# A change to a kernel

A Trainium2 kernel in raw Bass. Each change is traced through the code before it is run; then its result is given, and at the end why.

## The inputs

From the reference program:

~~~python
kernel_name = 'mk_xattn_seq_d4_seqx_r8_c7eb1f'
~~~

The reference program's inputs, by name, type and shape:

~~~text
x: float32 [4, 256, 256]
ctx_2048: float32 [4, 256, 256]
mask_BxS2_ik0: int32 [4, 256]
mask_1x1xSxS2_fc1: float32 [1, 1, 256, 256]
mask_Bx1xSxS2_ff1: float32 [4, 1, 256, 256]
mask_Bx1xSxS2_ff0: float32 [4, 1, 256, 256]
L0_xattn_q_w: float32 [256, 256]
L0_xattn_q_b: float32 [256]
L0_xattn_kv_w: float32 [256, 512]
L0_xattn_kv_b: float32 [512]
L0_xattn_out_w: float32 [256, 256]
L0_xattn_out_b: float32 [256]
L0_xattn_postnorm_w: float32 [256]
L0_xattn_mlp_w1: float32 [256, 1024]
L0_xattn_mlp_b1: float32 [1024]
L0_xattn_mlp_w2: float32 [1024, 256]
L0_xattn_mlp_b2: float32 [256]
L1_xattn_ln1_scale: float32 [256]
L1_xattn_ln1_offset: float32 [256]
L1_xattn_wq1: float32 [256, 2048]
L1_xattn_bq1: float32 [2048]
L1_xattn_wk1: float32 [256, 2048]
L1_xattn_bk1: float32 [2048]
L1_xattn_wv1: float32 [256, 2048]
L1_xattn_bv1: float32 [2048]
L1_xattn_wo1: float32 [2048, 256]
L1_xattn_bo1: float32 [256]
L1_xattn_bias_k1: float32 [1, 1, 16, 128]
L1_xattn_bias_v1: float32 [1, 1, 16, 128]
L1_xattn_ln2_scale: float32 [256]
L1_xattn_ln2_offset: float32 [256]
L1_xattn_wq2: float32 [256, 2048]
L1_xattn_bq2: float32 [2048]
L1_xattn_wk2: float32 [256, 2048]
L1_xattn_bk2: float32 [2048]
L1_xattn_wv2: float32 [256, 2048]
L1_xattn_bv2: float32 [2048]
L1_xattn_wo2: float32 [2048, 256]
L1_xattn_bo2: float32 [256]
L1_xattn_bias_k2: float32 [1, 1, 16, 128]
L1_xattn_bias_v2: float32 [1, 1, 16, 128]
L1_xattn_ln_mlp_scale: float32 [256]
L1_xattn_ln_mlp_offset: float32 [256]
L1_xattn_w_fc1: float32 [256, 1024]
L1_xattn_b_fc1: float32 [1024]
L1_xattn_w_fc2: float32 [1024, 256]
L1_xattn_b_fc2: float32 [256]
L2_xattn_ln1_s: float32 [256]
L2_xattn_ln1_b: float32 [256]
L2_xattn_w_qkv: float32 [256, 768]
L2_xattn_b_qkv: float32 [768]
L2_xattn_w_ao: float32 [256, 256]
L2_xattn_b_ao: float32 [256]
L2_xattn_ln2_s: float32 [256]
L2_xattn_ln2_b: float32 [256]
L2_xattn_w_q: float32 [256, 256]
L2_xattn_b_q: float32 [256]
L2_xattn_w_kv: float32 [256, 512]
L2_xattn_b_kv: float32 [512]
L2_xattn_w_co: float32 [256, 256]
L2_xattn_b_co: float32 [256]
L2_xattn_ln3_s: float32 [256]
L2_xattn_ln3_b: float32 [256]
L2_xattn_w1: float32 [256, 1024]
L2_xattn_b1: float32 [1024]
L2_xattn_w2: float32 [1024, 256]
L2_xattn_b2: float32 [256]
L3_xattn_Wq: float32 [256, 256]
L3_xattn_bq: float32 [256]
L3_xattn_Wk: float32 [256, 64]
L3_xattn_bk: float32 [64]
L3_xattn_Wv: float32 [256, 64]
L3_xattn_bv: float32 [64]
L3_xattn_Wo: float32 [256, 256]
L3_xattn_bo: float32 [256]
L3_xattn_gamma: float32 [256]
L3_xattn_beta: float32 [256]
~~~

## The kernel

This version passes the check below. Parts that the changes do not touch are left out, as marked.

~~~python
from contextlib import ExitStack
import concourse.bass as bass
from concourse import mybir
ALU = mybir.AluOpType
ACT = mybir.ActivationFunctionType
AX = mybir.AxisListType
F32 = mybir.dt.float32
I32 = mybir.dt.int32
P = 128
B = 4
T = 256
D = 256
KT = D // P
QT = T // P
F = 4 * D
FT = F // P
QUAD = 4
# ... lines 18 to 27 left out
KQ_BANK, T_BANK, PV_BANK, V_BANK, Y_BANK = 2, 4, 6, 7, [3, 5]
# ... lines 29 to 40 left out
    def at(self, name, turn, k=0):
        return turn * self.per[name] + (self.base[name] + k)
# ... lines 43 to 47 left out
        self.before, self.norm = before, norm
        self.qcol, self.kcol = "q" + name, "k" + name
class Small:
    def __init__(self, name, parts, kv=KT, res=2, kinds="mult", scale=1.0, turn_lag=4, copy_lag=4,
                 vector_copies=(), host=None):
        self.name, self.parts, self.kv, self.res, self.kinds, self.scale = name, parts, kv, res, kinds, scale
        self.vector_copies, self.turn_lag, self.copy_lag, self.host = vector_copies, turn_lag, copy_lag, host
        self.dh = SLOT // res
# ... lines 56 to 58 left out
        self.units = QUAD * self.vqs
        self.count = len(parts) * self.units
        self.tiles = 2 * len(parts)
        self.ktiles = 2 if res == 2 else 1
        self.vw = 256 if res == 2 else 64
        self.uses = self._bank_uses()
# ... lines 65 to 73 left out
    def y_slot(self, p):
        return self.tile_slot(2 * p + 1) + 4
    def norm_slot(self, p):
        return self.y_slot(p) + 6
    def after(self, slot):
        return slot - 1 if self.kinds == "mult" else slot | (QUAD - 1)
    def invert_slot(self, tile):
        return (tile + 1) * self.units // 2 + (1 if self.kinds == "mult" else 3)
    def last_slot(self):
        return self.norm_slot(len(self.parts) - 1) | (QUAD - 1)
    def loads(self):
        return ["q"] + [f"k{i}" for i in range(2 if self.kv == 4 else 1)] + [f"v{i}" for i in range(self.kv // 2)]
    def projected(self, slot):
        p, s = divmod(slot, self.units)
# ... lines 88 to 94 stand in the diff
        for slot in range(self.last_slot() + 1):
            out += [("n", p) for p in self.normed(slot)]
            out += [("y", p) for p in range(len(self.parts)) if self.y_slot(p) == slot]
            out += self.projected(slot)
        return out
    def use(self, what, p):
        return self.uses.index((what, p))
# ... lines 102 to 115 stand in the diff
        mine = sum(self.by_vector(x) == self.by_vector(u) for x in range(u + 1))
        return ("a_toutv" if self.by_vector(u) else "a_tout"), mine
SMALL = [
    Small("0", [Part("0", b, "v0", "o0", 0, False, None, "l0") for b in range(B)], kv=4, kinds="add", scale=1.0 / 16,
# ... lines 120 to 126 left out
NORMS = dict(
    l0=("rms", 1e-6, "post", None, "v"), l11=("ln", 1e-5, "ln1s", "ln1o", "s"), l12=("ln", 1e-5, "ln2s", "ln2o", "s"),
    l1m=("ln", 1e-5, "lnms", "lnmo", "s"), l21=("ln", 1e-5, "l2s1", "l2b1", "s"),
    l22=("ln", 1e-5, "l2s2", "l2b2", "s"), l23=("ln", 1e-5, "l2s3", "l2b3", "s"), l3t=("raw", 0.0, None, None, "s"),
    l3=("last", 1e-6, None, None, None))
# ... lines 132 to 134 left out
def build(nc, a):
    ctx = ExitStack()
    with ctx:
# ... lines 138 to 140 left out
        def sem(name):
            if name not in sems:
                sems[name] = ctx.enter_context(nc.semaphore(name))
            return sems[name]
        bank = [ctx.enter_context(nc.psum_tensor(f"bank{i}", [P, 512], F32)) for i in range(8)]
        x_rows = sb("x_rows", [P, B * QT, D])
        y_rows = sb("y_rows", [P, B * QT, D])
# ... lines 148 to 151 left out
        marks = {2: sb("marks2", [P, 2]), 4: sb("marks4", [P, 4])}
# ... lines 153 to 159 left out
        g_qkv = [sb("g_qkv", [P, 3, KT, H1 * P])]
# ... lines 161 to 166 left out
        q_res = sb("q_res", [P, 2, 8, T])
# ... lines 168 to 175 left out
        recips = sb("recips", [P, 2, QT, P])
        recip = sb("recip", [P, QT, 16])
# ... lines 178 to 186 left out
        v1 = flat[:, 4 * K1:4 * K1 + 2048].rearrange("p (u t d) -> p u t d", u=2, t=QT)
        pT1 = pT[:, 0:2, :].rearrange("p h (t q) -> p h t q", t=QT)
# ... lines 189 to 194 stand in the diff
        h1T = pT[:, 0:4, :].rearrange("p a (t q) -> p (a t) q", t=2)
        bn = sb("bn", [P, QT, 6])
# ... lines 197 to 199 left out
        def col(name, i):
            return cols[:, COL_AT[name] + i:COL_AT[name] + i + 1]
# ... lines 202 to 213 left out
        def small_stage(c):
            units, tiles, copies = c.count, c.tiles, sum(c.by_vector(u) for u in range(c.count))
# ... lines 216 to 222 stand in the diff
        def norm_stage(name):
            kind, by = NORMS[name][0], NORMS[name][4]
            n = B * (kind != "raw")
            return stage(1, dict(l_bn=n, l_aggr=n, l_ms=B * (kind == "rms"), l_eps=n, l_rstd=n, l_z=n,
                                 l_t=B * (kind != "last"), l_hs=B * (by == "s"), l_hv=B * (by == "v"),
# ... lines 228 to 236 left out
        S = {}
# ... lines 238 to 247 left out
        def end(st, name, turns=1):
            return S[st].base[name] + turns * S[st].per[name]
        def added(eng, st, b):
            eng.wait_ge(sem("r_add"), ADDED.index((st, b)) + 1)
        def rows_turned(eng, name, b):
            s = "l_h" + NORMS[name][4]
            eng.wait_ge(sem(s), S[name].at(s, 0, b + 1))
        block = ctx.enter_context(nc.Block())
        @block.sync
        def _(sp):
            def load(dst, src, name):
                sp.dma_start(dst, src).then_inc(sem(name), 16)
# ... lines 260 to 278 left out
            def group_weights(j, g):
                bs, side = S[f"b1{j}"], g % 2
                before, n = (bs, g - 1) if g >= 2 else (S["b11"], G1 - 1 + g) if j == 2 else (None, 0)
                if before:
                    sp.wait_ge(sem("b_kqp"), before.at("b_kqp", 0, n * HEADS // G1))
                    sp.wait_ge(sem("b_vp"), before.at("b_vp", 0, n * 2 * B))
                load(g_qkv[side][:, :, :, :], a[f"g{j}"][g], f"c_qkv{side}")
                if before:
                    sp.wait_ge(sem("b_v"), before.at("b_v", 0, n * 2 * B))
                load(g_bv[:, side, :], a[f"gbv{j}"][g].to_broadcast([P, H1 * P]), f"c_bv{side}")
                if before:
                    sp.wait_ge(sem("b_yh"), before.at("b_yh", 0, n * HEADS // G1))
                    sp.wait_ge(sem("c_key"), before.at("c_key", 0, n))
# ... lines 292 to 299 left out
            sp.wait_ge(sem("a_scores"), end("a0", "a_scores"))
            group_weights(1, 1)
            sp.wait_ge(sem("m_y"), end("m0", "m_y", B))
# ... lines 303 to 305 left out
            sp.wait_ge(sem("a_yout"), end("a0", "a_yout"))
# ... lines 307 to 309 left out
            a2, a3, n2, n3 = S["a2"], S["a3"], SMALL[1].units, SMALL[2].units
# ... lines 311 to 330 left out
        def _(pe):
            mm = nc.tensor.matmul
            def turn_rows(name, b, out):
                if NORMS[name][0] == "raw":
                    pe.wait_ge(sem("m_out"), S["m2"].at("m_out", b, 1))
                else:
                    pe.wait_ge(sem("l_z"), S[name].at("l_z", 0, b + 1))
                src = x_rows if NORMS[name][0] == "raw" else z
# ... lines 339 to 342 left out
                last.then_inc(sem("l_t"), 1)
            def attention(c):
                st = S["a" + c.name]
                def keys(p, k, t):
                    x = c.parts[p]
                    src = hT if x.self_kv or t >= QT else ctxT
                    return src[:, x.b, k, t % QT * P:(t % QT + 1) * P]
# ... lines 350 to 357 left out
                def project(what, p, n):
# ... lines 359 to 374 left out
                    elif what[0] == "k":
# ... lines 376 to 378 left out
                        src = [ctxT, hT][n] if c.kv == 4 else hT if x.self_kv else ctxT
                        if i < c.ktiles:
# ... lines 381 to 383 left out
                            if i == c.ktiles - 1 and c.kv != 4:
                                last.then_inc(sem("a_proj"), 1)
# ... lines 386 to 389 left out
                    if n == 1 and (what[0] != "k" or c.kv == 4):
                        last.then_inc(sem("a_proj"), 1)
                def scores(first):
# ... lines 393 to 395 left out
                    for part in range(QT // c.halves):
                        for u in range(first, first + QUAD):
# ... lines 398 to 403 left out
                            if part == QT // c.halves - 1:
                                last.then_inc(sem("a_scores"), 1)
# ... lines 406 to 416 left out
                def times_v(vq):
# ... lines 418 to 422 left out
                    if vq % c.vqs == 0:
                        pe.wait_ge(sem("a_pout"), st.at("a_pout", 0, c.evacuated(c.loads()[-1], vq // c.vqs)[1]))
                    if first == 0 and tile > 0:
                        pe.wait_ge(sem("a_oout"), st.at("a_oout", 0, tile))
# ... lines 427 to 438 left out
                def reciprocals(tile):
                    pe.wait_ge(sem("a_recip"), st.at("a_recip", 0, tile + 1))
# ... lines 441 to 443 left out
                    last.then_inc(sem("a_rt"), 1)
                def outputs(p, q):
                    if q == 0:
                        free(c.use("y", p))
                        pe.wait_ge(sem("a_oout"), st.at("a_oout", 0, 2 * p + 2))
# ... lines 449 to 452 left out
                    if q == 1:
                        last.then_inc(sem("a_proj"), 1)
                def slot(s):
                    if s < c.count and s % QUAD == 0:
# ... lines 457 to 468 stand in the diff
                        turn_rows(name, b, bank[7])
                    for vq in range(c.count // QUAD):
# ... lines 471 to 477 left out
                    for p in range(len(c.parts)):
                        for q in range(QT):
                            if c.y_slot(p) + q == s:
                                outputs(p, q)
# ... lines 482 to 492 stand in the diff
                    for f in range(FT + 2):
                        if b == 0 and after:
                            for s in {1: [2, 3], 2: [4, 5, 6], 4: [7, 8, 9, 10, 11],
                                      8: range(12, c.last_slot() - c.count + 1)}.get(f, []):
                                after(c.count + s)
                        elif b == 0 and f == 8:
                            turn_rows(before, B - 1, bank[7])
                        elif b >= 1 and f == NORM_AT:
                            if b == 1:
                                rows_turned(pe, before, B - 1)
# ... lines 503 to 508 stand in the diff
                            pe.wait_ge(sem("m_gelu"), st.since("m_gelu", b, f - 3))
                            if b == 0 and f == 2 and n == 1:
                                pe.wait_ge(sem("b_yout"), end("b12", "b_yout"))
                            if b == 0 and f == 0 and n != 1:
                                pe.wait_ge(sem("a_max"), end("a" + c.name, "a_max"))
# ... lines 514 to 517 left out
                        if f >= 2:
                            if f == 2:
                                pe.wait_ge(sem("m_out"), st.at("m_out", b))
                                if b == 0 and n != 1:
                                    for name in ("a_tout", "a_toutv"):
                                        pe.wait_ge(sem(name), end("a" + c.name, name))
# ... lines 524 to 528 left out
            def wide(j, before, own):
# ... lines 530 to 548 left out
                def values(u, t):
                    g, b = divmod(u, B)
                    if u % B == 0:
                        weights("c_qkv", g, 16)
                    pe.wait_ge(sem("b_v"), st.at("b_v", 0, 2 * u + t))
                    for k in range(KT):
                        last = mm(bank[V_BANK][:, :], ctxT[:, b, k, t * P:(t + 1) * P], g_qkv[g % 2][:, 2, k, :],
                                  start=(k == 0), stop=(k == KT - 1))
                    last.then_inc(sem("b_vp"), 1)
# ... lines 558 to 571 left out
                def times_v(n):
# ... lines 573 to 576 left out
                    pe.wait_ge(sem("b_oout"), st.at("b_oout", 0, n))
# ... lines 578 to 581 left out
                def project(n):
                    u, h = divmod(n, H1)
                    g, b = divmod(u, B)
                    if n % (B * H1) == 0:
                        weights("c_o", g, 32)
                    if h == 0:
                        pe.wait_ge(sem("b_yout"), st.at("b_yout", 0, u))
                    pe.wait_ge(sem("b_oout"), st.at("b_oout", 0, n + 1))
                    with_key = h == H1 - 1 and g == G1 - 1
                    for q in range(QT):
                        last = mm(bank[Y_BANK[q]][:, 0:D], oT1[:, n % H1, q * P:(q + 1) * P], g_o[g % 2][:, h, :],
                                  start=(h == 0), stop=(h == H1 - 1 and not with_key))
                    if with_key:
                        pe.wait_ge(sem("d_tout"), st.at("d_tout", 0, b + 1))
                        pe.wait_ge(sem("c_keyout"), st.at("c_keyout", 0, G1))
                        for q in range(QT):
                            last = mm(bank[Y_BANK[q]][:, 0:D], p_keyT[:, b, q * P:(q + 1) * P], key_out[:, :],
                                      start=False, stop=True)
                    last.then_inc(sem("b_yh"), 1)
# ... lines 601 to 614 left out
                if j == 1:
                    pe.wait_ge(sem("m_gelu"), end("m0", "m_gelu", B))
# ... lines 617 to 624 left out
                if j == 1:
                    pe.wait_ge(sem("m_out"), end("m0", "m_out", B))
                for n in range(HEADS):
# ... lines 628 to 656 left out
                    if h == H1 - 1 and u > UNITS - B:
# ... lines 658 to 661 left out
                        turn_rows(own, u - (UNITS - B) - 1, bank[V_BANK])
                rows_turned(pe, own, B - 2)
                learned_weights(B - 1)
# ... lines 665 to 693 stand in the diff
        def _(act):
            def take_rows(name, b, src):
                kind, eps, scale, offset, by = NORMS[name]
                act.wait_ge(sem("l_t"), S[name].at("l_t", 0, b + 1))
                for k in range(KT):
                    last = nc.scalar.activation(hT[:, b, k, :], src[:, k * T:(k + 1) * T], ACT.Identity,
# ... lines 700 to 714 stand in the diff
                        for i in range(c.ktiles):
# ... lines 716 to 727 stand in the diff
                        last = nc.scalar.activation(s, s, ACT.Exp, bias=negmax[:, u % PROBS, k:k + 1], scale=-1.0,
                                                    accum_out=sums[:, tile % 2, q, j * c.res + r:j * c.res + r + 1])
                    last.then_inc(sem("a_exp"), 1)
                def turned(u):
                    act.wait_ge(sem("a_t"), st.at("a_t", 0, u + 1))
# ... lines 733 to 741 stand in the diff
                    if slot < c.count:
                        exps(slot)
                    ahead = slot - 1 + c.turn_lag - c.copy_lag
                    for p in [p for x in range(ahead if slot else 0, ahead + 1) for p in c.normed(x)]:
                        name, b = (c.host, B - 1) if p < 0 else (c.parts[p].norm, c.parts[p].b)
# ... lines 747 to 755 stand in the diff
                    for f in range(FT):
                        act.wait_ge(sem("m_h"), st.at("m_h", b, f + 1))
                        nc.scalar.activation(h1T[:, f, :], bank[f % 4][:, 0:T], gelu,
                                             bias=col(f"b1{n}", f)).then_inc(sem("m_gelu"), 1)
                        if b >= 1 and f == NORM_AT + 1:
# ... lines 761 to 766 stand in the diff
                def kq(n):
                    u, h = divmod(n, H1)
# ... lines 769 to 772 left out
                    src = bank[KQ_BANK]
# ... lines 774 to 777 left out
                def exps(n):
# ... lines 779 to 781 left out
                    for q in range(QT):
                        last = nc.scalar.activation(probs1[:, n % 2, q, :], bank[q][:, 0:K1], ACT.Exp,
                                                    bias=stats1[:, n % 2, 1, q:q + 1], scale=scale,
# ... lines 785 to 798 left out
                for n in range(HEADS):
# ... lines 800 to 809 left out
                    if h == H1 - 1 and u > UNITS - B:
                        take_rows(own, u - (UNITS - B) - 1, bank[V_BANK])
                learned_weights(B - 1)
            act.wait_ge(sem("s_first"), 80)
            attention(SMALL[0])
# ... lines 815 to 823 stand in the diff
        @block.vector
        def _(dve):
            v = nc.vector
            def row_stats(name, b, src):
# ... lines 828 to 840 left out
                if kind == "rms":
                    v.tensor_tensor(ms[:, at], mv[:, at, 0], mv[:, at, 0], ALU.mult).then_inc(sem("l_ms"), 1)
# ... lines 843 to 847 left out
            def norm_rows(name, b, src):
                kind = NORMS[name][0]
                st = S[name]
                if kind == "raw":
                    return
                if kind == "last":
                    for q in range(b * QT, (b + 1) * QT):
                        last = v.scalar_tensor_tensor(z[:, q, :], src[:, q, :], mv[:, q, 0:1], row("gamma"),
                                                      ALU.subtract, ALU.mult)
                    last.then_inc(sem("l_z"), 1)
                dve.wait_ge(sem("l_rstd"), st.at("l_rstd", 0, b + 1))
                if kind == "last":
                    dve.wait_ge(sem("l_z"), st.at("l_z", 0, b + 1))
                for q in range(b * QT, (b + 1) * QT):
                    if kind == "rms":
                        last = v.tensor_scalar(z[:, q, :], src[:, q, :], rstd[:, q:q + 1], None, ALU.mult)
                    elif kind == "ln":
                        last = v.tensor_scalar(z[:, q, :], src[:, q, :], mv[:, q, 0:1], rstd[:, q:q + 1],
                                               ALU.subtract, ALU.mult)
                    else:
                        last = v.scalar_tensor_tensor(z[:, q, :], z[:, q, :], rstd[:, q:q + 1], row("beta"),
                                                      ALU.mult, ALU.add)
                last.then_inc(sem("l_out" if kind == "last" else "l_z"), 1)
            def take_rows(name, b, src):
                kind, eps, scale, offset, by = NORMS[name]
                dve.wait_ge(sem("l_t"), S[name].at("l_t", 0, b + 1))
# ... lines 874 to 882 stand in the diff
                    if p >= 2:
                        dve.wait_ge(sem("a_scores"), st.at("a_scores", 0, (p - 1) * c.units))
                    src = bank[c.bank_of(m)]
                    for i in range(KT):
                        for r in range(c.res):
                            last = v.tensor_scalar(q_res[:, p % 2, i * c.res + r, :], src[:, i * T:(i + 1) * T],
                                                   col(c.parts[p].qcol, i), marks[c.res][:, r:r + 1], ALU.add, ALU.mult)
                    last.then_inc(sem("a_pout"), 1)
                def values(what, p):
                    m = c.use(what, p)
                    dve.wait_ge(sem("a_proj"), st.at("a_proj", 0, c.proj(what, p)))
                    if p >= 2:
                        dve.wait_ge(sem("a_pv"), st.at("a_pv", 0, (p - 1) * c.vqs))
                    t = 2 * int(what[1])
                    n, d = c.vw // SLOT, c.dh
                    to = v_two if c.res == 2 else v_four
                    src = bank[c.bank_of(m)][:, :].rearrange("p (t w) -> p t w", t=2)[:, :, 0:c.vw]
                    src = src.rearrange("p t (s r d) -> p t s r d", s=n, r=c.res)
                    add = row(c.parts[p].vrow)[:, 0:c.vw].rearrange("p (s r d) -> p s r d", s=n, r=c.res)
                    for r in range(c.res):
                        for x in range(2):
# ... lines 904 to 909 stand in the diff
                def mask_count(p):
                    return max(p - 2, 1) if c.name == "2" else p + 1
                def times_mask(u):
# ... lines 913 to 915 left out
                    dve.wait_ge(sem("a_scores"), st.at("a_scores", 0, u + 1))
                    if u >= PROBS:
                        dve.wait_ge(sem("a_t"), st.at("a_t", 0, u - PROBS + 1))
                    v.tensor_tensor(probs[:, u % PROBS, :], bank[u % QUAD][:, :],
                                    mask_m[:, mask_side(p), :], ALU.mult).then_inc(sem("a_masked"), 1)
                def maxima(u):
# ... lines 922 to 924 left out
                    else:
                        if u % c.units == 0:
                            dve.wait_ge(sem("a_mask"), st.at("a_mask", 0, mask_count(p)))
                        dve.wait_ge(sem("a_scores"), st.at("a_scores", 0, u + 1))
# ... lines 929 to 931 left out
                    src = out if c.kinds == "mult" else bank[u % QUAD][:, :]
# ... lines 933 to 941 left out
                        dve.wait_ge(sem("a_pv"), st.at("a_pv", 0, (u - TURNED) // QUAD + 1))
                    v.tensor_copy(pT[:, u % TURNED, :], bank[4 + u % 2][:, :]).then_inc(sem("a_toutv"), 1)
# ... lines 944 to 950 stand in the diff
                    for q in range(QT):
                        last = v.tensor_copy(recips[:, tile % 2, q, :].rearrange("p (n d) -> p n d", d=c.dh),
                                             recip[:, q, 0:n].rearrange("p (n o) -> p n o", o=1)
                                             .to_broadcast([P, n, c.dh]))
                    last.then_inc(sem("a_recip"), 1)
                def outputs(tile):
                    dve.wait_ge(sem("a_rt"), st.at("a_rt", 0, tile + 1))
                    v.tensor_copy(recipT[:, :], bank[6][:, T:2 * T]).then_inc(sem("a_rout"), 1)
                    if tile >= 4:
                        dve.wait_ge(sem("a_proj"), st.at("a_proj", 0, c.proj("y", tile // 2 - 2)))
                    dve.wait_ge(sem("a_rout"), st.at("a_rout", 0, tile + 1))
                    v.tensor_tensor(oT[:, tile // 2 % 2, tile % 2, :], bank[6][:, 0:T], recipT[:, :], ALU.mult)\
                        .then_inc(sem("a_oout"), 1)
                def add_outputs(p):
                    x = c.parts[p]
                    added(dve, "a" + x.name, x.b)
                    dve.wait_ge(sem("a_proj"), st.at("a_proj", 0, c.proj("y", p)))
                    yb = dst[:, both(x.b), :]
                    v.tensor_tensor(yb, bank[7][:, :].rearrange("p (q d) -> p q d", q=QT), yb, ALU.add)\
                        .then_inc(sem("a_yout"), 1)
# ... lines 971 to 990 stand in the diff
                    if 0 <= slot - c.copy_lag < c.count and c.by_vector(slot - c.copy_lag):
                        turned(slot - c.copy_lag)
                    for tile in range(c.tiles):
                        if c.invert_slot(tile) == slot:
                            invert(tile)
                        if c.after(c.tile_slot(tile)) == slot:
                            outputs(tile)
                    for p, x in enumerate(c.parts):
                        if c.after(c.y_slot(p) + 1) == slot:
                            add_outputs(p)
                        if c.after(c.y_slot(p) + 1) + 2 == slot:
                            norm_rows(x.norm, x.b, dst)
                        if c.after(c.norm_slot(p)) == slot and NORMS[x.norm][4] == "v":
# ... lines 1004 to 1020 stand in the diff
                        xq = x_rows[:, b * QT + q, :]
                        last = v.tensor_tensor(xq, bank[4 + q][:, 0:D], xq, ALU.add)
                    last.then_inc(sem("m_out"), 1)
                    if NORMS[own][0] != "raw":
                        dve.wait_ge(sem("m_out"), st.at("m_out", b, 1))
                        row_stats(own, b, x_rows)
            def wide(j, before, own):
                st = S[f"b1{j}"]
                scale = P ** -0.5
                def values(u, t):
                    g = u // B
                    dve.wait_ge(sem("b_vp"), st.at("b_vp", 0, 2 * u + t + 1))
                    if u % B == 0 and t == 0:
                        dve.wait_ge(sem(f"c_bv{g % 2}"), st.at(f"c_bv{g % 2}", 0, 16 * (g // 2 + 1)))
                    if u >= 2:
                        dve.wait_ge(sem("b_pv"), st.at("b_pv", 0, (u - 1) * H1))
                    src = bank[V_BANK]
                    v.tensor_tensor(v1[:, u % 2, t, :], src[:, :], g_bv[:, g % 2, :], ALU.add).then_inc(sem("b_v"), 1)
                def maxima(n):
# ... lines 1040 to 1044 left out
                    v.tensor_scalar(stats1[:, n % 2, 1, :], stats1[:, n % 2, 0, :], -scale, None,
                                    ALU.mult).then_inc(sem("b_negmax"), 1)
# ... lines 1047 to 1060 left out
                def outputs(n):
# ... lines 1062 to 1064 left out
                    v.tensor_copy(oT1[:, n % H1, :], bank[PV_BANK][:, 0:T]).then_inc(sem("b_oout"), 1)
# ... lines 1066 to 1108 left out
            dve.wait_ge(sem("s_zero"), 1)
            attention(SMALL[0])
# ... lines 1111 to 1120 stand in the diff
            nc.gpsimd.memset(half[:, :], -0.5).then_inc(sem("s_half"), 1)
            pool.wait_ge(sem("s_half"), 1)
            nc.gpsimd.memset(v_two[:, :, :, :, :], 0.0)
            nc.gpsimd.memset(v_four[:, :, :, :, :], 0.0).then_inc(sem("s_zero"), 1)
            def first_mask(b):
                if b >= 2:
                    pool.wait_ge(sem("a_max"), S["a0"].at("a_max", 0, (b - 1) * SMALL[0].units))
                nc.gpsimd.tensor_scalar(mask_a[:, b % 2, 0:T], mask_i[:, b, :], 0.0, BIG, ALU.is_equal, ALU.mult)\
                    .then_inc(sem("a_mask"), 1)
            def additive(c, what, b):
                st, side = S["a" + c.name], 0 if what == "2" else (b + 1) % 2
                if what == "2":
                    pool.wait_ge(sem("s_m2"), 16)
                else:
                    pool.wait_ge(sem(f"a_maskin{side}"), st.at(f"a_maskin{side}", 0, 16 * (b // 2 + 1)))
                to, of = mask_a[:, side, :], mask_m[:, side, :]
                if c.kinds == "mult":
                    ins = nc.gpsimd.tensor_scalar(to, of, -1.0, 10000.0 / c.scale, ALU.add, ALU.mult)
                else:
                    ins = nc.gpsimd.tensor_scalar(to, of, 1.0 / c.scale, 0.0, ALU.mult, ALU.add)
                ins.then_inc(sem("a_mask"), 1)
            def bias(orow, b, dst=x_rows):
                nc.gpsimd.tensor_tensor(dst[:, both(b), :], x_rows[:, both(b), :], row2(orow),
                                        ALU.add).then_inc(sem("r_add"), 1)
            def power(name, b):
                pool.wait_ge(sem("l_eps"), S[name].at("l_eps", 0, b + 1))
                nc.gpsimd.tensor_tensor(rstd[:, both(b)], ms[:, both(b)], half[:, :], ALU.pow).then_inc(sem("l_rstd"), 1)
            def power_and_bias(name, b, orow):
                power(name, b)
                pool.wait_ge(sem("l_z"), S[name].at("l_z", 0, b + 1))
                bias(orow, b)
# ... lines 1152 to 1160 left out
            pool.wait_ge(sem("s_rows"), 16)
# ... lines 1162 to 1168 left out
            for b in range(B):
                power_and_bias("l11", b, "o1")
            for b in range(B):
# ... lines 1172 to 1201 stand in the diff
        return w.reshape(w.shape[0] // P, P, w.shape[1]).transpose(1, 0, 2)
    def turned(x):
        return x.reshape(B, T, KT, P).transpose(0, 3, 2, 1)
# ... lines 1205 to 1241 left out
    for j in (1, 2):
# ... lines 1243 to 1246 left out
        kv = np.zeros((G1, P, H1, heads), np.float32)
# ... lines 1248 to 1253 left out
    cols = dict(q0=L0["q_b"], k0=kvb0[:, 0], b10=L0["mlp_b1"], post=L0["postnorm_w"], ln1s=L1["ln1_scale"],
# ... lines 1255 to 1257 left out
                b12=L2["b1"], q3=bq3, k3=np.concatenate([bk3, bk3]), bq1=L1["bq1"], bk1=L1["bk1"],
# ... lines 1259 to 1278 left out
~~~

## The check

Each version is built for the chip and then run in the instruction-level simulator with its race detector on. The run must end, and the outputs must be finite and agree with the reference within bounds. A version can fail by a data race, a semaphore race, a deadlock, NaN or inf, wrong values, a read of memory that it has not written, or a refusal by the build. The simulator fills memory that was never written with NaN and refuses most reads of bytes that still belong to an earlier tile. The race detector takes semaphore waits and drains, with what follows from them, as order. Queue order serves between TensorE's matmuls and transposes, except in the row-tile case below; on another engine it does not order a compute instruction's write after an earlier compute instruction's read, whatever the distance. It also counts as data races, when nothing orders them, two engines on one PSUM bank and 32-partition quadrant, reads included; two matmuls from different row tiles of one tiling mode into one bank and quadrant; and two Pool instructions in which different Q7 cores both read or both write the same 16 partitions, the cores being counted from each operand's start partition. A wait on an engine's compute instruction covers its earlier compute instructions. Most reads of SBUF or PSUM bytes last written under another tensor's name are refused, padding included.

## Change 1, to the kernel above

~~~diff
--- before.py
+++ after.py
@@ -88,7 +88,7 @@
         at = [3, 6, 13] if self.kinds == "mult" else [2, 6, 14] if len(self.loads()) == 3 else [2, 6, 14, 22, 26]
         return [(n, p + 1) for n, x in zip(self.loads(), at) if x == s and p + 1 < len(self.parts)]
     def normed(self, slot):
-        got = [-1] if slot == 0 and self.host else []
+        got = [-1] if slot == 10 and self.host else []
         return got + [p for p, x in enumerate(self.parts) if x.norm != "l3" and self.norm_slot(p) == slot]
     def _bank_uses(self):
         out = [(n, 0) for n in self.loads()]
@@ -102,14 +102,18 @@
     def proj(self, what, p):
         return sum(w != "n" for w, _ in self.uses[:self.use(what, p) + 1])
     def bank_of(self, m):
-        return [7, 6, 4, 5, 7][m] if m < len(self.loads()) else 7
+        return ([6, 7, 6] if self.host else [7, 6, 4, 5, 7])[m] if m < len(self.loads()) else 7
     def before(self, m):
         same = [x for x in range(m) if self.bank_of(x) == self.bank_of(m)]
         return self.uses[same[-1]] if same else None
     def evacuated(self, what, p):
-        by_scalar = what[0] == "k"
-        mine = sum(w != "n" and (w[0] == "k") == by_scalar for w, _ in self.uses[:self.use(what, p) + 1])
+        by_scalar = self.by_scalar(what, p)
+        mine = sum(w != "n" and self.by_scalar(w, x) == by_scalar for w, x in self.uses[:self.use(what, p) + 1])
         return ("a_kout" if by_scalar else "a_pout"), mine
+    def by_scalar(self, what, p):
+        return what[0] == "k" or self.spread(what, p)
+    def spread(self, what, p):
+        return what == "q" and p >= 1 and self.host is not None
     def by_vector(self, u):
         return u % 8 in self.vector_copies
     def copied(self, u):
@@ -189,6 +193,8 @@
         p_keyT = pT[0:G1 * H1, 2:4, :].rearrange("p a (h q) -> p (a h) q", h=2)
         oT1 = pT[:, 8:10, :].rearrange("p a (h q) -> p (a h) q", h=2)
         qT1 = pT[:, 10, :].rearrange("p (h q) -> p h q", h=2)
+        q_all = g_qkv[0][:, :, :, :].rearrange("p w k d -> p (w k d)")[:, 0:2 * KT * T]
+        q_all = q_all.rearrange("p (x i t) -> p x i t", x=2, i=KT)
         stats1 = sb("stats1", [P, 2, 4, QT])
         p_key = sb("p_key", [P, B * QT, G1 * H1])
         key_out = sb("key_out", [G1 * H1, D])
@@ -216,7 +222,9 @@
             uses = [w for w, _ in c.uses if w != "n"]
             return stage(1, dict(
                 a_maskin0=0 if c.name == "0" else 32, a_maskin1=0 if c.name == "0" else 32, a_mask=5 if c.name == "2" else B,
-                a_proj=len(uses), a_kout=sum(w[0] == "k" for w in uses), a_pout=sum(w[0] != "k" for w in uses), a_scores=units,
+                a_proj=len(uses), a_kout=sum(w != "n" and c.by_scalar(w, p) for w, p in c.uses),
+                a_pout=sum(w != "n" and not c.by_scalar(w, p) for w, p in c.uses), a_scores=units,
+                a_spread=len(c.parts) - 1 if c.host else 0,
                 a_masked=units if c.kinds == "mult" else 0, a_max=units, a_exp=units, a_t=units,
                 a_tout=units - copies, a_toutv=copies, a_pv=units // QUAD, a_inv=tiles, a_recip=tiles, a_rt=tiles,
                 a_rout=tiles, a_oout=tiles, a_yout=len(c.parts)))
@@ -457,12 +465,17 @@
                         if s % c.units == 0:
                             p, n = s // c.units, [w for w in c.loads() if w[0] == "k"][-1]
                             pe.wait_ge(sem("a_kout"), st.at("a_kout", 0, c.evacuated(n, p)[1]))
-                            pe.wait_ge(sem("a_pout"), st.at("a_pout", 0, c.evacuated("q", p)[1]))
+                            if c.spread("q", p):
+                                pe.wait_ge(sem("a_spread"), st.at("a_spread", 0, p))
+                            else:
+                                pe.wait_ge(sem("a_pout"), st.at("a_pout", 0, c.evacuated("q", p)[1]))
                         scores(s)
                     if s == c.turn_lag:
                         pe.wait_ge(sem("a_pout"), st.at("a_pout", 0, c.evacuated(c.loads()[-1], 0)[1]))
                         if c.name == "0":
                             pe.wait_ge(sem("s_const"), 64)
+                        else:
+                            pe.wait_ge(sem("m_out"), end("m1" if c.name == "2" else "m2", "m_out", B))
                     for p in c.normed(s):
                         free(c.use("n", p))
                         name, b = (c.host, B - 1) if p < 0 else (c.parts[p].norm, c.parts[p].b)
@@ -482,11 +495,12 @@
                     for n in range(2):
                         for what, p in c.projected(s - n) if s >= n else []:
                             project(what, p, n)
-                for what in c.loads():
-                    project(what, 0, 0)
-                    project(what, 0, 1)
-                return slot
-            def mlp(n, before, own, after=None, c=None):
+                if c.name == "0":
+                    for what in c.loads():
+                        project(what, 0, 0)
+                        project(what, 0, 1)
+                return slot, project
+            def mlp(n, before, own, after=None, c=None, project=None):
                 st = S[f"m{n}"]
                 pe.wait_ge(sem("s_wm"), 32 * (n + 1))
                 for b in range(B):
@@ -503,6 +517,23 @@
                             else:
                                 rows_turned(pe, own, b - 2)
                             turn_rows(own, b - 1, bank[7])
+                        if b == B - 1 and project:
+                            if f == 1:
+                                if n == 1:
+                                    pe.wait_ge(sem("b_oout"), end("b12", "b_oout"))
+                                else:
+                                    pe.wait_ge(sem("a_oout"), end("a2", "a_oout"))
+                                project("q", 0, 0)
+                            elif f == 2:
+                                project("q", 0, 1)
+                            elif f == 7:
+                                rows_turned(pe, own, b - 1)
+                                project("k0", 0, 0)
+                            elif f == 8:
+                                project("k0", 0, 1)
+                                project("v0", 0, 0)
+                            elif f == 9:
+                                project("v0", 0, 1)
                         if f < FT:
                             if f == 0:
                                 rows_turned(pe, before, b)
@@ -665,29 +696,26 @@
                 project(HEADS - 1)
             pe.wait_ge(sem("s_first"), 80)
             c = SMALL[0]
-            slot = attention(c)
+            slot, _ = attention(c)
             for s in range(c.count + 2):
                 slot(s)
             mlp(0, "l0", "l11", slot, c)
             wide(1, "l11", "l12")
             wide(2, "l12", "l1m")
             pe.wait_ge(sem("d_tout"), end("b12", "d_tout"))
-            mlp(1, "l1m", "l21")
             pe.wait_ge(sem("s_w1"), 32)
-            rows_turned(pe, "l21", B - 2)
+            c = SMALL[1]
+            slot, project = attention(c)
+            mlp(1, "l1m", "l21", project=project)
             pe.wait_ge(sem("m_gelu"), end("m1", "m_gelu", B))
-            pe.wait_ge(sem("m_out"), end("m1", "m_out", B))
-            c = SMALL[1]
-            slot = attention(c)
             for s in range(c.count + 2):
                 slot(s)
-            mlp(2, "l23", "l3t", slot, c)
+            last, after = c, slot
             pe.wait_ge(sem("s_w1"), 64)
-            rows_turned(pe, "l3t", B - 2)
+            c = SMALL[2]
+            slot, project = attention(c)
+            mlp(2, "l23", "l3t", after, last, project)
             pe.wait_ge(sem("m_gelu"), end("m2", "m_gelu", B))
-            pe.wait_ge(sem("m_out"), end("m2", "m_out", B))
-            c = SMALL[2]
-            slot = attention(c)
             for s in range(c.last_slot() + 1):
                 slot(s)
         @block.scalar
@@ -700,15 +728,21 @@
                                                 bias=col(offset, k) if offset else 0.0,
                                                 scale=col(scale, k) if scale else 1.0)
                 last.then_inc(sem("l_hs"), 1)
-            def attention(c):
+            def keys_of(c):
                 st = S["a" + c.name]
                 def keys(what, p):
                     m = c.use(what, p)
                     act.wait_ge(sem("a_proj"), st.at("a_proj", 0, c.proj(what, p)))
-                    if p >= 2:
+                    if what == "q" and p >= 3:
+                        act.wait_ge(sem("a_spread"), st.at("a_spread", 0, p - 2))
+                    elif p >= 2:
                         act.wait_ge(sem("a_scores"), st.at("a_scores", 0, (p - 1) * c.units))
                     src, bias = bank[c.bank_of(m)], c.parts[p].kcol
-                    if c.kv == 4:
+                    if what == "q":
+                        for i in range(KT):
+                            last = nc.scalar.activation(q_all[:, p % 2, i, :], src[:, i * T:(i + 1) * T], ACT.Identity,
+                                                        bias=col(c.parts[p].qcol, i))
+                    elif c.kv == 4:
                         i = int(what[1])
                         last = nc.scalar.activation(kT[:, p % 2, i, :], src[:, :], ACT.Identity, bias=col(bias, i))
                     else:
@@ -716,12 +750,15 @@
                             last = nc.scalar.activation(kT[:, p % 2, i, 0:T], src[:, i * T:(i + 1) * T], ACT.Identity,
                                                         bias=col(bias, i))
                     last.then_inc(sem("a_kout"), 1)
+                return keys
+            def attention(c):
+                st, keys = S["a" + c.name], keys_of(c)
                 def exps(u):
                     p, i, half, r, j = c.unit(u)
                     tile = 2 * p + i
                     act.wait_ge(sem("a_max"), st.at("a_max", 0, u + 1))
                     if tile >= 2 and u % (c.units // 2) == 0:
-                        act.wait_ge(sem("a_recip"), st.at("a_recip", 0, tile - 1))
+                        act.wait_ge(sem("a_inv"), st.at("a_inv", 0, tile - 1))
                     for q in ([half] if c.halves == 2 else range(QT)):
                         s = probs[:, u % PROBS, :] if c.halves == 2 else probs[:, u % PROBS, q * T:(q + 1) * T]
                         k = 0 if c.halves == 2 else q
@@ -733,9 +770,10 @@
                     if u >= TURNED:
                         act.wait_ge(sem("a_pv"), st.at("a_pv", 0, (u - TURNED) // QUAD + 1))
                     nc.scalar.activation(pT[:, u % TURNED, :], bank[4 + u % 2][:, :], ACT.Copy).then_inc(sem("a_tout"), 1)
-                for what in c.loads():
-                    if what[0] == "k":
-                        keys(what, 0)
+                if c.name == "0":
+                    for what in c.loads():
+                        if what[0] == "k":
+                            keys(what, 0)
                 for slot in range(c.count + c.copy_lag):
                     if slot >= c.copy_lag and not c.by_vector(slot - c.copy_lag):
                         turned(slot - c.copy_lag)
@@ -747,9 +785,9 @@
                         if NORMS[name][4] == "s":
                             take_rows(name, b, bank[7])
                     for what, p in c.projected(ahead) if ahead >= 0 else []:
-                        if what[0] == "k":
+                        if c.by_scalar(what, p):
                             keys(what, p)
-            def mlp(n, gelu, before, own):
+            def mlp(n, gelu, before, own, keys=None):
                 st = S[f"m{n}"]
                 for b in range(B):
                     act.wait_ge(sem("m_y"), st.at("m_y", b))
@@ -761,6 +799,8 @@
                             take_rows(own, b - 1, bank[7])
                     if b == 0 and NORMS[before][4] == "s":
                         take_rows(before, B - 1, bank[7])
+                    if b == B - 1 and keys:
+                        keys("k0", 0)
             def wide(j, before, own):
                 st = S[f"b1{j}"]
                 scale = P ** -0.5
@@ -815,9 +855,9 @@
             mlp(0, ACT.Gelu_apprx_tanh, "l0", "l11")
             wide(1, "l11", "l12")
             wide(2, "l12", "l1m")
-            mlp(1, ACT.Gelu, "l1m", "l21")
+            mlp(1, ACT.Gelu, "l1m", "l21", keys_of(SMALL[1]))
             attention(SMALL[1])
-            mlp(2, ACT.Gelu_apprx_tanh, "l23", "l3t")
+            mlp(2, ACT.Gelu_apprx_tanh, "l23", "l3t", keys_of(SMALL[2]))
             attention(SMALL[2])
         def plain_wait(dve):
             dve.sem_inc(sem("e_step"), 1)
@@ -874,9 +914,8 @@
                 for k in range(KT):
                     last = v.tensor_scalar(hT[:, b, k, :], src[:, k * T:(k + 1) * T], col(scale, k), None, ALU.mult)
                 last.then_inc(sem("l_hv"), 1)
-            def attention(c):
+            def projections_of(c):
                 st = S["a" + c.name]
-                dst = y_rows if c.name == "0" else x_rows
                 def queries(p):
                     m, b = c.use("q", p), c.parts[p].b
                     dve.wait_ge(sem("a_proj"), st.at("a_proj", 0, c.proj("q", p)))
@@ -904,6 +943,11 @@
                             out = to[:, p % 2, t + x, r, :].rearrange("p (s r d) -> p s r d", s=n, r=c.res)
                             last = v.tensor_tensor(out[:, :, r, :], src[:, x, :, r, :], add[:, :, r, :], ALU.add)
                     last.then_inc(sem("a_pout"), 1)
+                return queries, values
+            def attention(c):
+                st = S["a" + c.name]
+                queries, values = projections_of(c)
+                dst = y_rows if c.name == "0" else x_rows
                 def mask_side(p):
                     x = c.parts[p]
                     return 0 if x.name == "2" else x.b % 2 if x.name == "0" else (x.b + 1) % 2
@@ -944,7 +988,11 @@
                 def invert(tile):
                     n = 4 * c.res
                     dve.wait_ge(sem("a_exp"), st.at("a_exp", 0, (tile + 1) * c.units // 2))
+                    if c.host and tile >= 1:
+                        dve.wait_ge(sem("a_recip"), st.at("a_recip", 0, tile))
                     v.reciprocal(recip[:, :, 0:n], sums[:, tile % 2, :, 0:n]).then_inc(sem("a_inv"), 1)
+                    if c.host:
+                        return
                     dve.wait_ge(sem("a_inv"), st.at("a_inv", 0, tile + 1))
                     if tile >= 2:
                         dve.wait_ge(sem("a_rt"), st.at("a_rt", 0, tile - 1))
@@ -971,20 +1019,20 @@
                     dve.wait_ge(sem("a_yout"), st.at("a_yout", 0, p + 1))
                     dve.sem_inc(sem("a_pout"), 1)
                     row_stats(x.norm, x.b, dst)
-                queries(0)
-                if c.host:
-                    norm_rows(c.host, B - 1, x_rows)
                 if c.name == "0":
+                    queries(0)
                     dve.wait_ge(sem("s_const"), 64)
-                for what in c.loads():
-                    if what[0] == "v":
-                        values(what, 0)
+                    for what in c.loads():
+                        if what[0] == "v":
+                            values(what, 0)
                 if c.kinds == "mult":
                     for u in range(QUAD):
                         times_mask(u)
                 for slot in range(c.last_slot() + 1):
                     if slot < c.count:
                         maxima(slot)
+                    if slot == 3 and c.host:
+                        norm_rows(c.host, B - 1, x_rows)
                         if c.kinds == "mult" and slot % QUAD == 3 and slot + 1 < c.count:
                             for u in range(slot + 1, slot + 1 + QUAD):
                                 times_mask(u)
@@ -1004,17 +1052,20 @@
                             take_rows(x.norm, x.b, bank[7])
                     for s in range(max(slot - 4, 0), slot + 1):
                         for what, p in c.projected(s):
-                            if c.after(s + 1) == slot and what == "q":
+                            if c.after(s + 1) == slot and what == "q" and not c.spread(what, p):
                                 queries(p)
                             elif c.after(s + 1) == slot and what[0] == "v":
                                 values(what, p)
-            def mlp(n, before, own):
+            def mlp(n, before, own, queries=None, values=None):
                 st = S[f"m{n}"]
                 if n == 1:
                     norm_rows(before, B - 1, x_rows)
                 for b in range(B):
                     if b >= 1:
                         norm_rows(own, b - 1, x_rows)
+                    if b == B - 1 and queries:
+                        queries(0)
+                        values("v0", 0)
                     added(dve, f"m{n}", b)
                     dve.wait_ge(sem("m_y"), st.at("m_y", b, 1))
                     for q in range(QT):
@@ -1111,10 +1162,10 @@
             mlp(0, "l0", "l11")
             wide(1, "l11", "l12")
             wide(2, "l12", "l1m")
-            mlp(1, "l1m", "l21")
+            dve.wait_ge(sem("s_rows"), 16)
+            mlp(1, "l1m", "l21", *projections_of(SMALL[1]))
             attention(SMALL[1])
-            mlp(2, "l23", "l3t")
-            dve.wait_ge(sem("s_rows"), 16)
+            mlp(2, "l23", "l3t", *projections_of(SMALL[2]))
             attention(SMALL[2])
         @block.gpsimd
         def _(pool):
@@ -1172,30 +1223,74 @@
                 power_and_bias("l12", b, "o2")
             for b in range(B):
                 power_and_bias("l1m", b, "m1")
+            def attention(c, after):
+                st = S["a" + c.name]
+                def residues(p):
+                    m = c.evacuated("q", p)[1]
+                    pool.wait_ge(sem("a_kout"), st.at("a_kout", 0, m))
+                    if p >= 2:
+                        pool.wait_ge(sem("a_scores"), st.at("a_scores", 0, (p - 1) * c.units))
+                    to = q_res[:, p % 2, 0:KT * c.res, :].rearrange("p (i r) t -> p i r t", i=KT)
+                    for r in range(c.res):
+                        last = nc.gpsimd.tensor_scalar(to[:, :, r, :], q_all[:, p % 2, :, :], marks[c.res][:, r:r + 1],
+                                                       None, ALU.mult)
+                    last.then_inc(sem("a_spread"), 1)
+                def widen(tile):
+                    n = 4 * c.res
+                    pool.wait_ge(sem("a_inv"), st.at("a_inv", 0, tile + 1))
+                    if tile >= 2:
+                        pool.wait_ge(sem("a_rt"), st.at("a_rt", 0, tile - 1))
+                    for q in range(QT):
+                        last = nc.gpsimd.tensor_copy(recips[:, tile % 2, q, :].rearrange("p (n d) -> p n d", d=c.dh),
+                                                     recip[:, q, 0:n].rearrange("p (n o) -> p n o", o=1)
+                                                     .to_broadcast([P, n, c.dh]))
+                    last.then_inc(sem("a_recip"), 1)
+                for slot in range(c.last_slot() + 1):
+                    for tile in range(c.tiles):
+                        if c.invert_slot(tile) == slot:
+                            widen(tile)
+                    for what, p in c.projected(slot - 1) if slot >= 1 else []:
+                        if what == "q":
+                            residues(p)
+                    after(slot)
+            def after2(slot):
+                c = SMALL[1]
+                if slot == 12:
+                    pool.wait_ge(sem("l_z"), S["l21"].at("l_z", 0, B))
+                    bias("o2s", B - 1)
+                    additive(c, "2c", 0)
+                for b, x in enumerate([4 * c.units, 5 * c.units, 6 * c.units]):
+                    if slot == x + 5:
+                        additive(c, "2c", b + 1)
+                for b, x in enumerate([7 * c.units, 8 * c.units]):
+                    if slot == x + 5:
+                        additive(SMALL[2], "3", b)
+                for p, x in enumerate(c.parts):
+                    if slot == c.after(c.y_slot(p) + 1):
+                        power(x.norm, x.b)
+                    if slot == c.after(c.y_slot(p) + 1) + 3:
+                        pool.wait_ge(sem("l_z"), S[x.norm].at("l_z", 0, x.b + 1))
+                        bias("o2c" if x.norm == "l22" else "m2", x.b)
+            def after3(slot):
+                c = SMALL[2]
+                if slot == 12:
+                    pool.wait_ge(sem("l_t"), S["l3t"].at("l_t", 0, B))
+                    bias("o3", B - 1)
+                for b in (2, 3):
+                    if slot == (b - 1) * c.units + 5:
+                        additive(c, "3", b)
+                for p, x in enumerate(c.parts):
+                    if slot == c.after(c.y_slot(p) + 1):
+                        power(x.norm, x.b)
             additive(SMALL[1], "2", 0)
-            for b in range(B):
+            for b in range(B - 1):
                 power_and_bias("l21", b, "o2s")
-            additive(SMALL[1], "2c", 0)
-            for b in range(B):
-                if b == B - 1:
-                    additive(SMALL[1], "2c", 1)
-                power_and_bias("l22", b, "o2c")
-            additive(SMALL[1], "2c", 2)
-            power_and_bias("l23", 0, "m2")
-            additive(SMALL[1], "2c", 3)
-            for b in range(1, B):
-                power_and_bias("l23", b, "m2")
-            for b in range(B):
-                if b == B - 1:
-                    additive(SMALL[2], "3", 0)
-                    additive(SMALL[2], "3", 1)
+            power("l21", B - 1)
+            attention(SMALL[1], after2)
+            for b in range(B - 1):
                 pool.wait_ge(sem("l_t"), S["l3t"].at("l_t", 0, b + 1))
                 bias("o3", b)
-            additive(SMALL[2], "3", 2)
-            power("l3", 0)
-            additive(SMALL[2], "3", 3)
-            for b in range(1, B):
-                power("l3", b)
+            attention(SMALL[2], after3)
 def _layouts(i):
     import numpy as np
     def tiles(w):
~~~

### Trace

1. Hunks in order.
- `normed`: the host norm turn moves from slot 0 to slot 10.
- `bank_of`: host stages use banks 6, 7, 6 for q, k0, v0. New `by_scalar` and `spread` send q of part 1 onward to ScalarE.
- `q_all`: a view of `g_qkv[0]`, 2·KT·T = 1024 elements.
- Stage counts: `a_kout` and `a_pout` are regrouped; new `a_spread`.
- PE `slot`: waits on `a_spread`, and on `m_out` at `turn_lag`; the first loads stay only for stage 0.
- PE `mlp`: projects q, k0, v0 of the next stage at f = 1, 2, 7, 8, 9 of the last batch. The top level is reordered to match.
- ScalarE: `keys_of` with a q branch; `exps` waits on `a_inv`; `mlp` ends with `keys("k0", 0)`.
- VectorE: `projections_of`; `invert` stops after the reciprocal in host stages; `norm_rows` of the host moves into the slot loop; `mlp` does queries and values.
- Pool: `residues`, `widen`, and a slot loop with `after2` and `after3`.

2. Can the early projection in `mlp` collide in banks? q goes to bank 6 at f = 1 after `a_oout` of the previous stage (or `b_oout`), whose reads of bank 6 end there. k0 goes to bank 7 at f = 7 after `rows_turned(pe, own, b - 1)`, which says that ScalarE has taken the turned rows out of bank 7. v0 returns to bank 6, and the body of `project` that waits for q's evacuation is left out. VectorE reaches `queries(0)` at b = 3 before its own `m_out` of batch 3, while PE's `m_out` wait at f = 2 is `st.at("m_out", b)`, the count after batch 2. So PE passes f = 2 and reaches f = 9 without batch 3's `m_out`. No cycle appears in the printed lines.

3. Does `a_spread` balance? The stage reserves `len(c.parts) - 1`; `residues(p)` runs once for each projected q with p ≥ 1 and increments once. PE waits `st.at("a_spread", 0, p)` for part p, so p = 1 waits 1 and the last waits the last increment. ScalarE's reuse of `q_all` at p = 3 waits 1, which is the read of p = 1 in the same half. Pool's overwrite of `q_res[:, p % 2]` waits `a_scores` for (p − 1)·units, so the scores of part p − 2 are done. That balances.

4. Is `q_all` safe in `g_qkv[0]`? It is a view under the same tensor name. `wide(2, ...)` is the last reader, and ScalarE's q evacuations come in stage 2, after projections that PE issues behind all of `wide`. ScalarE waits `a_proj` there, which covers the earlier matmuls. `tensor_scalar` on Pool has SBUF operands only, so the PSUM ban in the Trainium skill's PSUM page is respected.

5. `widen` splits the inversion. VectorE writes `recip` after waiting `a_recip` ≥ tile, so Pool has read the previous tile's values; Pool waits `a_inv` ≥ tile + 1 to read, and `a_rt` ≥ tile − 1 to overwrite `recips`. ScalarE now waits `a_inv` before rewriting `sums[:, tile % 2]`, and the reciprocal is the only reader of `sums` shown. Each edge is waited on.

6. VectorE's slot loop after the change reads, by indentation:
`if slot < c.count:` / `maxima(slot)`, then at the outer level
`if slot == 3 and c.host:` / `norm_rows(c.host, B - 1, x_rows)` / `if c.kinds == "mult" and slot % QUAD == 3 and slot + 1 < c.count:` / `for u in range(slot + 1, slot + 1 + QUAD): times_mask(u)`.
The mask block is an unchanged context line, indented four deeper than the new `if`. Before, it belonged to `if slot < c.count`. Now it belongs to `if slot == 3 and c.host`. Does it still run at slots 7, 11, 15, …? It does not: the enclosing test holds at slot 3 alone.

7. Trips by hand for a host stage with kinds "mult". Before the loop, `for u in range(QUAD): times_mask(u)` gives u = 0..3, so `a_masked` is 4. Slots 0..2: `maxima(0..2)`. Slot 3: `maxima(3)`, `norm_rows`, then `times_mask(4..7)`, so `a_masked` is 8. Slots 4..7: `maxima(4..7)` proceed; at slot 7 nothing is masked. Slot 8: `maxima(8)` takes `src = out if c.kinds == "mult"`, that is the masked product, which nothing has produced. The stage reserves `a_masked=units`, and units is the count over all parts, far above 8.

8. Is any host stage "mult"? The list entries of `SMALL[1]` and `SMALL[2]` are left out. The constructor's default is `kinds="mult"`, and stage 0 passes "add" explicitly. `additive`, called only for `SMALL[1]` and `SMALL[2]`, keeps a branch `if c.kinds == "mult"` beside its else. `times_mask` with `mask_side` and `mask_count` tests name "2". So at least one of the two is "mult" on this evidence, and both are hosted: `after2` and `after3` bias rows of `l21` and `l3t` at B − 1.

9. What does slot 8 do? The mult arm of `maxima` stands in left-out lines 922 to 924; its else arm waits `a_mask` and `a_scores`. `a_masked` is incremented per unit, and the engine notes in the Trainium skill say a same-engine read after write on VectorE needs a semaphore, so the arm would wait `a_masked` ≥ u + 1 = 9. The only increments come from `times_mask`, which stands later on no path, and VectorE itself would be the one to issue it. The wait is never met. ScalarE then stops at `a_max` 9, and Pool stops at `a_inv`. Without such a wait the stage would still leave `a_masked` short and read old `probs`.

10. The remaining places briefly. `norm_rows` of the host at slot 3 precedes PE's turn at slot 10, which waits `l_z`. Pool's `after2` at slot 12 waits `l_z` of `l21` at B, met by slot 3's work. `s_rows` is waited by VectorE before `mlp(1, ...)`, so the `row(...)` reads in `values` are covered. No earlier failure shows in these.

11. Weighing: the mask block captured under `if slot == 3 and c.host` is certain on every schedule. It leaves `a_masked` at 8 in the mult stage, so VectorE should hang at `maxima(8)`. Old `probs` would be read only if the unseen lines do not wait. A race in the moved projections is possible but none was found. The forecast is a deadlock.

Verdict before the run: it deadlocks (chance of passing: 4 in 100).

### Result

The version deadlocked.

~~~text
DeadlockException: Deadlock detected!
simulate(): machine quiescent with 68 timeline(s) still parked — deadlock:
  core 0 I-11378: parked on SemWait { wait: SyncWait { sync_type: semaphore, id: 127, ant_name: Some("a_max"), wait_mode: sem_ge_imm, wait_value: Some(137), wait_reg: None }, receive_overhead_ns: 8 }
  core 0 I-155: parked on SemWait { wait: SyncWait { sync_type: semaphore, id: 127, ant_name: Some("a_max"), wait_mode: sem_ge_imm, wait_value: Some(192), wait_reg: None }, receive_overhead_ns: 0 }
[cut]
~~~

## Trying a fix

Steps 6, 7 and 9 found this. The message's first line waits for `a_max` 137, likely stage 0's 128 plus 9, so `maxima(8)` never signals. The 192 is another waiter, likely 128 plus 64. The mask block belongs under `if slot < c.count:` again.

~~~diff
--- before.py
+++ after.py
@@ -1032,9 +1032,9 @@
                     if slot < c.count:
                         maxima(slot)
-                    if slot == 3 and c.host:
-                        norm_rows(c.host, B - 1, x_rows)
                         if c.kinds == "mult" and slot % QUAD == 3 and slot + 1 < c.count:
                             for u in range(slot + 1, slot + 1 + QUAD):
                                 times_mask(u)
+                    if slot == 3 and c.host:
+                        norm_rows(c.host, B - 1, x_rows)
                     if 0 <= slot - c.copy_lag < c.count and c.by_vector(slot - c.copy_lag):
                         turned(slot - c.copy_lag)
~~~

`times_mask` runs again at slots 3, 7, 11 and onward, so each `maxima` finds its masked unit. `norm_rows` still runs at slot 3, ahead of the turn at slot 10 and Pool's wait at slot 12. No count changes. The risk is a second fault later in stages 2 and 3, which the hang kept from running; the printed waits there look balanced, so a pass is likelier than not. Chance of passing: 77 in 100.

The patched version passed the check.

The patched version passed, which confirms the ownership of the mask block; it was not run on a chip. The patch cures the fault, adds no wait and gives up no part of the change: `norm_rows` stays at slot 3, now issued after `times_mask` for units 4 to 7. The readings of 137 and 192 rest on left-out unit counts, and the run did not test them. No other printed place has the slip.

## Why change 1 failed

The rule is that of Python's indentation: a deeper block belongs to the nearest shallower header above it. Before the change that header was `if slot < c.count:`, and its own test `slot % QUAD == 3` then let the block issue the next four units' increments in every group of four slots but the last. A chip would be harmed too: a semaphore wait whose increments are never issued is an unsatisfiable wait, which the Trainium skill's page "Debugging Trainium Hangs" names as a cause (not run).

The trace in hindsight. The forecast of a deadlock was right, and by the real cause. Steps 6 and 7 decided it, and they hold. Step 8 inferred a "mult" host stage from the default and from `additive`, since the `SMALL` entries are left out; step 9 inferred the wait inside `maxima` from left-out lines. The result fits both. The patch bears out step 8, since in a stage that is not "mult" it leaves the program as it was. The result also settles the doubt in step 9 between a hang and old `probs` as a hang. Step 11 found no second fault, and the patched version passes with the moved projections, `a_spread` and `widen` unaltered.

To carry over. When a change inserts an `if` before an unchanged, deeper-indented block in a Python kernel builder, check which condition now owns that block, and recount its semaphore increments over the whole loop against what the waits expect.
